# A change to a kernel

A Trainium2 kernel in raw Bass. Each change is traced through the code before it is run; then its result is given, and at the end why.

## The inputs

From the reference program:

~~~python
kernel_name = 'mk_xattn_seq_d4_seqx_r8_dd26f0'
~~~

The reference program's inputs, by name, type and shape:

~~~text
x: float32 [16, 64, 128]
ctx_1024: float32 [16, 64, 128]
itok_BxS_0_255: int32 [16, 64]
mask_BxS2_bf1: bool [16, 64]
L0_xattn_sa_in_w: float32 [384, 128]
L0_xattn_sa_in_b: float32 [384]
L0_xattn_sa_out_w: float32 [128, 128]
L0_xattn_sa_out_b: float32 [128]
L0_xattn_ca_q_w: float32 [128, 128]
L0_xattn_ca_q_b: float32 [128]
L0_xattn_ca_k_w: float32 [128, 128]
L0_xattn_ca_k_b: float32 [128]
L0_xattn_ca_v_w: float32 [128, 128]
L0_xattn_ca_v_b: float32 [128]
L0_xattn_ca_o_w: float32 [128, 128]
L0_xattn_ca_o_b: float32 [128]
L0_xattn_ffn_w1: float32 [512, 128]
L0_xattn_ffn_b1: float32 [512]
L0_xattn_ffn_w2: float32 [128, 512]
L0_xattn_ffn_b2: float32 [128]
L0_xattn_ln1_g: float32 [128]
L0_xattn_ln1_b: float32 [128]
L0_xattn_ln2_g: float32 [128]
L0_xattn_ln2_b: float32 [128]
L0_xattn_ln3_g: float32 [128]
L0_xattn_ln3_b: float32 [128]
L1_xattn_W_state: float32 [128, 128]
L1_xattn_b_state: float32 [128]
L1_xattn_W_token: float32 [128, 128]
L1_xattn_b_token: float32 [128]
L1_xattn_W_out: float32 [128, 128]
L1_xattn_b_out: float32 [128]
L1_xattn_W_upd: float32 [256, 128]
L1_xattn_b_upd: float32 [128]
L1_xattn_ln_gamma: float32 [128]
L1_xattn_ln_beta: float32 [128]
L2_xattn_Wq: float32 [128, 128]
L2_xattn_bq: float32 [128]
L2_xattn_Wk: float32 [128, 128]
L2_xattn_bk: float32 [128]
L2_xattn_Wv: float32 [128, 128]
L2_xattn_bv: float32 [128]
L2_xattn_W1: float32 [512, 128]
L2_xattn_b1: float32 [512]
L2_xattn_W2: float32 [128, 512]
L2_xattn_b2: float32 [128]
L2_xattn_ln_g: float32 [128]
L2_xattn_ln_b: float32 [128]
L3_xattn_gamma_q: float32 [128]
L3_xattn_gamma_kv: float32 [128]
L3_xattn_Wq: float32 [128, 128]
L3_xattn_Wk: float32 [128, 128]
L3_xattn_Wv: float32 [128, 128]
L3_xattn_Wo: float32 [128, 128]
~~~

## The kernel

This version passes the check below. Parts that the changes do not touch are left out, as marked.

~~~python
import concourse.bass as bass
from concourse import mybir
from contextlib import ExitStack
B, T, D, H, DH = 16, 64, 128, 16, 8
TOK = B * T
G = 4
GB = B // G
GT = GB * T
NJ = GT // 128
R = 4
HH = H // R
STRIDE = 4
K16 = T // STRIDE
F_CHUNKS = 4
EPS = 1e-5
EPS_RMS = 1.1920929e-07
EPS_DEN = 1e-6
SCALE = DH ** -0.5
BIG = 1e30
KEY_BIG = 3e38
MATS = ["sa_k", "sa_q", "ident", "center", "sa_v",
        "ca_q", "ca_k", "ca_v", "l1_q", "l1_k", "l1_v", "sa_o", "ca_o", "l1_updT", "l1_updsT", "l1_outT",
        "l2_q", "l2_k", "l2_v", "l3_q", "l3_k", "l3_v", "l3_o",
        "f_w1_0", "f_w1_1", "f_w1_2", "f_w1_3", "f_w2_0", "f_w2_1", "f_w2_2", "f_w2_3",
        "g_w1_0", "g_w1_1", "g_w1_2", "g_w1_3", "g_w2_0", "g_w2_1", "g_w2_2", "g_w2_3"]
SA_MATS, FIRST_MATS, NEXT_MATS = 2, 5, 23
COLS = ["sa_qb", "sa_kb", "ca_qb", "ca_kb", "l1_qb", "l1_kb", "l2_qb", "l2_kb",
# ... lines 28 to 30 left out
SMALL = {"head": (0, 4), "sel": (4, 4), "key": (8, 4), "half_head": (12, 32), "half_head_key": (44, 32), "pos": (76, 2)}
SMALL_N = 78
PATTERNS = ["halves", "later", "earlier"]
ATT = ["sa", "ca", "l1", "l2", "l3"]
MASKS = {"l1": 1, "l2": 2, "l3": 2}
P_UNITS = {"sa": NJ, "ca": 1, "l1": NJ, "l2": NJ, "l3": NJ}
P_SLOTS = 3
KEYS = {"sa": 0, "l1": 1, "l2": 2, "l3": 0}
VALUES = {"sa": 0, "ca": 1, "l1": 2, "l2": 0, "l3": 2}
V_BEFORE = {"l2": "sa", "l3": "l1"}
HEADS = {"sa": 0, "l1": 1, "l2": 0}
N_KEYS, N_HEADS, N_VALUES = 3, 2, 3
WC_OF = {"sa": 0, "ca": 1, "l1_upd": 2, "l1_res": 3, "f": 4, "l1": 8}
ROW_OF = {"sa": 0, "ca": 1, "f": 2, "l1": 3, "l2": 4}
W_BANK = {0: 3, 1: 2, 2: 3, 3: 3, 4: 3}
X_OF = {"x0": 0, "x1": 1, "x2": 0, "x3": 1, "x4": 0, "x5": 1, "x6": 0}
X_FROM = {"x1": "sa", "x2": "ca", "x3": "f", "x4": "l1", "x5": "l2"}
X_IN = {"sa": "x0", "ca": "x1", "f": "x2", "l1": "x3", "l2": "x4", "g": "x5", "l3": "x6"}
X_OUT = {"sa": "x1", "ca": "x2", "f": "x3", "l1": "x4", "l2": "x5"}
OWN = {"q": ["q_kept"], "m": ["m_row"], "av": ["divide"], "flip": ["attT"], "z": ["scale"], "flip_x": ["ln"],
       "h": ["gelu"], "y": ["x6"], "ms": ["floor"], "out": ["fin"], "k": ["k_kept"], "v": ["v_even", "v_odd"],
       "weights": ["weights_kept"], "ctx_rows": ["ctx_normed"]}
def turn_readers(k):
    step, name, g, i = k
    if step == "s":
        return [("max", name, g, 0)]
    return [("exp", name, g, x) for x in range(P_UNITS[name])]
def own_readers(k):
    step, name, g, i = k
    if step == "k" and name == "ca":
        return [("k_heads", name, g, 0)]
    return [(r,) + k[1:] for r in OWN[step]] if step != "av" else [("divide", name, g, 0)]
def timetable():
    jobs, tail = {}, {}
    def add(engine, cost, step, name="", g=0, i=0, after=()):
        after = [k + (0,) * (4 - len(k)) for k in after]
        jobs[step, name, g, i] = (engine, cost * SLOW if engine == "pe" else cost, after)
        return (step, name, g, i)
    groups = range(G)
    for n, (name, t) in enumerate((("x", 3.3), ("w0", 3.7), ("cols", 4.2), ("small", 4.7), ("w1", 5.5), ("x_rest", 7.),
                                   ("patterns", 7.5), ("ctx", 9.5), ("w2", 13), ("w3", 17), ("rest", 20))):
        add(f"load{n}", t, "load", name)
    def load(name):
        return ("load", name, 0, 0)
    w = [None] * 5
    for i, (cost, kept, after) in enumerate(((2.6, .6, [load("w2")]), (2., .6, [load("w3")]), (.8, .3, []),
                                             (3., .7, []), (.3, .5, []))):
        before = {2: [w[0]], 3: [w[2]], 4: [w[3]]}.get(i, [])
        x = add("pe", cost, "weights", "", W_BANK[i], i, after=after + before)
        w[i] = add("dve", kept, "weights_kept", "", W_BANK[i], i, after=[x])
    ones = add("pool", 2.5, "ones", after=[load("w1")])
    consts = add("pool", 1.5, "sel", after=[load("small")])
    patterns = add("pool", 1.5, "patterns", after=[load("patterns")])
    v_base = {}
    for name in ("sa", "ca", "l1"):
        v_base[name] = [add("pool", 3.2 if name != "ca" else .6, "v_base", name, after=[load("small")])]
    v_base["l2"] = v_base["l3"] = []
    km = add("dve", .7, "key_mask", after=[load("rest")])
    bands = [add("dve", 2.8, "band", i=i, after=[load("rest"), load("small")]) for i in range(2)]
    add("dve", .7, "gammas", after=[load("w3")])
    cms = add("act", 2.4, "ctx_ms", after=[load("rest")])
    crs = add("pool", 1.9, "ctx_rs", after=[cms])
    ctx_scaled = add("dve", 1.2, "ctx_scale", after=[crs])
# ... lines 94 to 96 left out
    for name in ATT:
        for g in groups:
            x = [load("x_rest" if g else "x")]
            after = x if name == "sa" else [load("w2"), load("ctx")]
            k_free, v_free = [], []
            if name == "sa":
                k_free, v_free = [load("w0")], [load("w1")]
            if name == "l3":
                after = [("ctx_normed", "", g), ("gammas", "")]
                k_free, v_free = [("t", "sa", g)], [("av", "l1", g, NJ - 1)]
            if name == "l2":
                k_free, v_free = [("s", "sa", g)], [("av", "sa", g, NJ - 1)]
            k = add("pe", .6, "k", name, g, after=after + k_free)
            if name != "ca":
                k = add("act", .42, "k_kept", name, g, after=[k, load("cols")])
            if name != "l3":
                add("dve", .45 if name == "ca" else 1.25, "k_heads", name, g, after=[k, load("small"), load("cols")])
            v = add("pe", .5, "v", name, g, after=after + v_free)
            add("dve", 1.2 if name == "ca" else .6, "v_even", name, g, after=[v] + v_base[name])
            if name != "ca":
                add("act", .6, "v_odd", name, g, after=[v] + v_base[name])
    for g in groups:
        k = load("x_rest" if g else "x")
        def attention(name, k):
            k = add("pe", .6, "q", name, g, after=[k, load("w2" if name != "sa" else "w0")])
            kept = [add("act", .42, "q_kept", name, g, after=[k, load("cols")])]
            heads = [add("dve", 1.25, "q_heads", name, g, after=kept + [load("small")])] if name != "ca" else []
            stacked = kept + [("k_heads", name, g, 0)] if name != "l3" else heads + [("k_kept", name, g, 0)]
            if name == "l1":
                stacked += [km, ones]
            if name == "l2":
                stacked.append(patterns)
            if name == "l3":
                stacked += bands + [patterns]
                sq = add("act", .35, "x_sq", name, g, after=[("x6", "g", g)])
                ms = add("pe", .2, "ms", name, g, after=[sq] + kept)
                floored = [add("dve", .2, "floor", name, g, after=[ms])]
            else:
                floored = []
                s = add("pe", {"ca": .5, "l2": 1.8, "l1": 1.5}.get(name, 1.2), "s", name, g, after=stacked)
                k = add("dve", .7 if name == "ca" else 2.25, "max", name, g, after=[s])
                k = add("dve", .4, "max_parts", name, g, after=[k, ones])
                k = add("pe", .3, "m", name, g, after=[k, ones])
                stacked = [add("act", .4, "m_row", name, g, after=[k]), consts] + heads
                if name != "ca":
                    stacked.append(("k_kept", name, g, 0))
            t = add("pe", {"ca": .5, "l1": 1.9, "l2": 2.1}.get(name, 1.7), "t", name, g, after=stacked)
            k = floored
            for i in range(P_UNITS[name]):
                p = add("act", .65 if name == "ca" else 1.05, "exp", name, g, i, after=[t])
                if name == "l3":
                    p = add("dve", 1.2, "square", name, g, i, after=[p])
                k = [add("pe", .75, "av", name, g, i, after=[p, ("v_even", name, g)] + k
                         + ([("v_odd", name, g)] if name != "ca" else []))]
            k = add("dve", .8, "divide", name, g, after=k)
            k = add("pe", .35, "flip", name, g, after=[k])
            return add("act", .4, "attT", name, g, after=[k])
        def norm(name, k):
            k = add("pe", 2.2 if name == "f" else .95, "z", name, g,
                    after=[k, ("weights_kept", "", W_BANK[4], 4)] + ([("weights_kept", "", W_BANK[1], 1)] if name == "f" else []))
            k = add("act", .62, "var", name, g, after=[k])
            k = add("pool", 1., "rstd", name, g, after=[k])
            k = add("dve", .42, "scale", name, g, after=[k])
            k = add("pe", .35, "flip_x", name, g, after=[k])
            return add("act", .45, "ln", name, g, after=[k])
        def hidden(name, k):
            for i in range(2):
                h = add("pe", .9, "h", name, g, i, after=[k])
                k = add("act", .95, "gelu", name, g, i, after=[h] + (bands + [cms] if name == "f" else []))
            return k
# ... lines 167 to 175 left out
        k = add("pe", 1.1, "out", "", g, after=[k])
        k = add("act", .4, "fin", "", g, after=[k])
        add("sp", .7, "store", "", g, after=[k])
    users = {}
    for k, (_, _, after) in jobs.items():
        for x in after:
            users.setdefault(x, []).append(k)
    def way(k):
        if k not in tail:
            tail[k] = jobs[k][1] + HOP + max([way(u) for u in users.get(k, [])], default=0)
        return tail[k]
    end, free, order, turns, ts, table, own = {}, {}, [], [], [], "exp", {}
    waiting = set(jobs)
    ready = {k for k in waiting if not jobs[k][2]}
    while waiting:
        best = None
        for k in ready:
# ... lines 193 to 199 left out
            if step == "exp":
                u = ts.index(("t", name, g, 0))
                if u >= P_SLOTS:
                    before = ts[u - P_SLOTS]
                    need.append(("av",) + before[1:3] + (P_UNITS[before[1]] - 1,))
            if any(x not in end for x in need):
                continue
            start = max([free.get(engine, 0)] + [end[x] for x in need])
            kind = {"exp": "relu" if name == "l3" else "exp", "gelu": "gelu"}.get(step)
            if kind in ("exp", "gelu") and kind != table:
                start += TABLE_LOAD
            urgency = way(k) - LEAD * g + AHEAD.get(step, 0) + AHEAD.get(f"{step} {name}", 0)
            rank = (start - WORTH * urgency, -urgency, k)
            if best is None or rank < best_rank:
                best, best_rank = (start, k), rank
        start, k = best
        engine, cost, _ = jobs[k]
        free[engine] = start + cost
        if k[0] == "gelu" or k[0] == "exp" and k[1] != "l3":
            table = k[0]
        end[k] = start + cost + (DMA_HOP if engine == "sp" else HOP)
        order.append(k)
        waiting.remove(k)
        ready.remove(k)
        ready |= {u for u in users.get(k, []) if u in waiting and all(x in end for x in jobs[u][2])}
        if k[0] in ("s", "t"):
            turns.append(k)
# ... lines 227 to 231 left out
HOP, DMA_HOP = 0.2, 2.0
LEAD = 5.3
TABLE_LOAD = 1.5
WORTH = 0.0054
SLOW = 1.03
AHEAD = {"out": -159, "flip_x f": 18, "v l3": -57, "q_heads sa": -30, "v l2": -45, "band": -186, "exp l3": 84,
         "ln ca": -54, "av l2": 18, "av l1": -21, "m_row l1": -153, "x_sq l3": -63, "gelu g": 105, "v_even l3": -243,
         "square l3": -201, "flip_x l1": 393, "k l2": -21, "z l2": -15, "divide l3": -237, "s l1": -21, "exp l1": 165,
         "q_heads l2": -105, "z ca": 27, "divide l1": 333, "exp sa": -72, "k_heads l1": -36, "flip sa": 21,
         "scale sa": -48, "v_even sa": -6, "s ca": -6, "ln l2": 36, "av sa": -9, "max_parts l1": 105, "t l3": -30,
         "attT l2": 159, "av l3": -30, "flip l2": -21, "ones": -21, "k_heads sa": 114, "floor l3": -90, "gammas": -21,
         "h g": -6, "attT sa": -24, "ln l1": -45, "flip_x l2": 15, "x6 g": -60, "scale f": 126, "k_kept l3": -90,
         "v_even l1": 6, "k_kept sa": 63, "m_row l2": -21, "q ca": 6, "m l1": -6}
ORDER = timetable()
SEEN, NTH = {}, {}
for k_ in ORDER:
    SEEN[k_[0]] = NTH[k_] = SEEN.get(k_[0], 0) + 1
TURN = [k_ for k_ in ORDER if k_[0] in ("s", "t")]
T_ORDER = [k_ for k_ in ORDER if k_[0] == "t"]
def nth(step, name="", g=0, i=0):
    return NTH[step, name, g, i]
def nth_all(step, name=""):
    return max(n for k, n in NTH.items() if k[:2] == (step, name))
def nth_of_layer(step, name, g, i=0):
    return sum(k[:2] == (step, name) and n <= NTH[step, name, g, i] for k, n in NTH.items())
def own_before(step, name, g, i=0):
    mine = [k for k in ORDER if k[0] in OWN and k[2] == g and not (k[0] == "av" and k[3])]
    n = mine.index((step, name, g, i))
    return [(r[0], NTH[r]) for r in own_readers(mine[n - 1]) if r in NTH] if n else []
def turn_before(step, name, g):
    n = TURN.index((step, name, g, 0))
    return [(r[0], NTH[r]) for r in turn_readers(TURN[n - 1])] if n else []
def last_av(t):
    return ("av",) + t[1:3] + (P_UNITS[t[1]] - 1,)
def build(nc, a, out):
    F, BF = mybir.dt.float32, mybir.dt.bfloat16
    ALU, ACT, AX = mybir.AluOpType, mybir.ActivationFunctionType, mybir.AxisListType
    ctx = ExitStack()
    with ctx:
        def sb(name, shape, dt=F):
            return ctx.enter_context(nc.sbuf_tensor(f"{name}_sb", shape, dt))
        sems = {}
        def sem(name):
            if name not in sems:
                sems[name] = ctx.enter_context(nc.semaphore(name))
            return sems[name]
        W = sb("W", [128, len(MATS), 128])
        V = sb("V", [128, len(COLS)])
        def mat(n):
            return W[:, MATS.index(n), :]
        def col(n):
            return V[:, COLS.index(n):COLS.index(n) + 1]
        x_buf = [sb("xa", [128, TOK]), sb("xb", [128, TOK])]
# ... lines 285 to 289 left out
        x_sq = hid[:, 0, :].rearrange("p (g n) -> p g n", g=G)
        q_kept = sb("q_kept", [128, G, GT])
        q_heads = sb("q_heads", [128, G, HH, GT])
        k_kept = [sb(f"k_kept{i}", [128, G, GT]) for i in range(N_KEYS)]
        k_heads = [sb(f"k_heads{i}", [128, G, HH, GT]) for i in range(N_HEADS)]
        kc_kept = sb("kc_kept", [128, G, GT])
        v_ext = [sb(f"v_ext{i}", [128, 2, G * NJ, H, DH + 1]) for i in range(N_VALUES)]
        probs = sb("probs", [128, P_SLOTS, NJ * 4 * GT])
        attT = sb("attT", [128, G, GT])
        fin = attT
        att = sb("att", [128, G, NJ, 128])
        idx = hid[:, 2, :].bitcast(mybir.dt.int32)
# ... lines 302 to 310 left out
        WC = sb("WC", [128, 9, 128])
# ... lines 312 to 317 left out
        identb = sb("identb", [128, 128], BF)
        small = sb("small", [128, SMALL_N])
        pat = sb("pat", [128, len(PATTERNS), 2, 64])
        patb = sb("patb", [128, len(PATTERNS), 2, 64], BF)
# ... lines 322 to 330 left out
        bank = [ctx.enter_context(nc.psum_tensor(f"bank{g}", [128, 512], F)) for g in range(G)]
        score = ctx.enter_context(nc.psum_tensor("score", [128, 4, 512], F))
        def const(n):
            a0, w = SMALL[n]
            return small[:, a0:a0 + w]
        def pattern(n):
            return patb[:, PATTERNS.index(n), :, :]
        def X(x):
            return x_buf[X_OF[x]]
        def tok(g):
            return slice(g * GT, (g + 1) * GT)
        def rows_of(r, n=32):
            return slice(32 * r, 32 * r + n)
        def of_batch(b):
            return slice(b * T, (b + 1) * T)
        block = ctx.enter_context(nc.Block())
        @block.sync
        def _(sp):
            sp.dma_start(x_buf[0][:, tok(0)], a["xT"][:, tok(0)]).then_inc(sem("x_first"), 16)
            sp.dma_start(W[:, 0:SA_MATS, :], a["mats"][:, 0:SA_MATS, :]).then_inc(sem("w0_loaded"), 16)
            sp.dma_start(V[:], a["cols"]).then_inc(sem("v_loaded"), 16)
            sp.dma_start(small[:], a["small"]).then_inc(sem("small_loaded"), 16)
            sp.dma_start(W[:, SA_MATS:FIRST_MATS, :], a["mats"][:, SA_MATS:FIRST_MATS, :]).then_inc(sem("w1_loaded"), 16)
            sp.dma_start(x_buf[0][:, GT:TOK], a["xT"][:, GT:TOK]).then_inc(sem("x_loaded"), 16)
            sp.dma_start(pat[:].rearrange("p a h n -> p (a h n)"), a["patterns"]).then_inc(sem("pat_loaded"), 16)
            sp.dma_start(ctxT[:], a["ctxT"]).then_inc(sem("ctx_loaded"), 16)
            sp.dma_start(W[:, FIRST_MATS:NEXT_MATS, :], a["mats"][:, FIRST_MATS:NEXT_MATS, :]
                         ).then_inc(sem("w2_loaded"), 16)
            sp.dma_start(W[:, NEXT_MATS:, :], a["mats"][:, NEXT_MATS:, :]).then_inc(sem("w3_loaded"), 16)
            sp.dma_start(cn[:], a["ctx"].rearrange("(n p) d -> p n d", p=128)).then_inc(sem("cn_loaded"), 16)
            sp.dma_start(km_u8[:], a["key_mask"].to_broadcast([128, TOK])).then_inc(sem("km_loaded"), 16)
            sp.dma_start(idx, a["idx"].to_broadcast([128, TOK])).then_inc(sem("idx_loaded"), 16)
            for step, name, g, i in ORDER:
                if step == "store":
                    sp.wait_ge(sem("fin"), nth("fin", "", g))
                    sp.dma_start(out[g * GT:(g + 1) * GT, :].rearrange("(j p) d -> p j d", p=128),
                                 fin[:, g, :].rearrange("p (j d) -> p j d", j=NJ)).then_inc(sem("stored"), 16)
            sp.wait_ge(sem("stored"), 16 * G)
        @block.tensor
        def _(pe):
            def take(step, name, g, i=0):
                for reader, n in own_before(step, name, g, i):
                    pe.wait_ge(sem(reader), n)
                return bank[g]
            def take_turn(step, name, g):
                for reader, n in turn_before(step, name, g):
                    pe.wait_ge(sem(reader), n)
            def mm(o, l, r, start=True, stop=True):
                return pe.matmul(o, l, r, start=start, stop=stop)
            def mm_onto(o, l, r, start):
                return pe.matmul(o, l, r, start=start, stop=True, skip_group_check=True)
            def x_ready(name, g):
                x = X_IN[name]
                if x == "x0":
                    pe.wait_ge(sem("x_loaded" if g else "x_first"), 16)
                elif x == "x6":
                    pe.wait_ge(sem("x6"), nth("x6", "g", g))
                else:
                    pe.wait_ge(sem("ln"), nth("ln", X_FROM[x], g))
            def weights(i):
                o = take("weights", "", W_BANK[i], i)
                if i == 0:
                    pe.wait_ge(sem("w1_loaded"), 16)
                    pe.wait_ge(sem("w2_loaded"), 16)
                    for c, n in enumerate(["sa_o", "ca_o", "l1_updT"]):
                        mm(o[:, c * 128:(c + 1) * 128], mat(n), mat("center"))
                    mm(o[:, 384:512], mat("l1_updsT"), mat("center"), stop=False)
                    last = mm(o[:, 384:512], mat("ident"), mat("center"), start=False)
                elif i == 1:
                    pe.wait_ge(sem("w1_loaded"), 16)
                    pe.wait_ge(sem("w3_loaded"), 16)
                    for c in range(F_CHUNKS):
                        last = mm(o[:, c * 128:(c + 1) * 128], mat(f"f_w2_{c}"), mat("center"))
                elif i == 2:
                    pe.wait_ge(sem("weights_kept"), nth("weights_kept", "", W_BANK[0], 0))
                    pe.wait_ge(sem("v_loaded"), 16)
                    last = mm(o[:, 0:128], mat("l1_outT"), WC[:, WC_OF["l1_upd"], :])
                elif i == 3:
                    pe.wait_ge(sem("weights_kept"), nth("weights_kept", "", W_BANK[2], 2))
                    for name, terms in (("sa", [("sa_vb", WC[:, 0, :]), ("sa_ob", mat("center"))]),
                                        ("ca", [("ca_vb", WC[:, 1, :]), ("ca_ob", mat("center"))]),
                                        ("f", [("f_b2", mat("center"))]),
                                        ("l1", [("l1_tb", WC[:, 8, :]), ("l1_ob", WC[:, WC_OF["l1_upd"], :]),
                                                ("l1_ub", mat("center"))]),
                                        ("l2", [("l2_vb", mat("center"))])):
                        c = ROW_OF[name]
                        for n, (b, m) in enumerate(terms):
                            last = mm(o[:, c:c + 1], m, col(b), start=n == 0, stop=n == len(terms) - 1)
                else:
                    pe.wait_ge(sem("weights_kept"), nth("weights_kept", "", W_BANK[3], 3))
# ... lines 421 to 425 left out
            def source(name, g):
                if name == "sa":
                    pe.wait_ge(sem("x_loaded" if g else "x_first"), 16)
                    return x_buf[0]
                pe.wait_ge(sem("w2_loaded"), 16)
                if name == "l3":
                    pe.wait_ge(sem("ctx_normed"), nth("ctx_normed", g=g))
                    pe.wait_ge(sem("gammas"), 1)
                    return ctxN
                pe.wait_ge(sem("ctx_loaded"), 16)
                return ctxT
            def keys(name, g):
                o = take("k", name, g)
                if name == "sa":
                    pe.wait_ge(sem("w0_loaded"), 16)
                mm(o[:, 0:GT], mat(f"{name}_k"), source(name, g)[:, tok(g)]).then_inc(sem("k"), 1)
            def values(name, g):
                o = take("v", name, g)
                if name == "sa":
                    pe.wait_ge(sem("w1_loaded"), 16)
                src = source(name, g)
                for j in range(NJ):
                    t = g * GT + j * 128
                    last = mm(o[:, j * 128:(j + 1) * 128], src[:, t:t + 128], mat(f"{name}_v"))
                last.then_inc(sem("v"), 1)
            def scores(name, g):
                take_turn("s", name, g)
                pe.wait_ge(sem("q_kept"), nth("q_kept", name, g))
                pe.wait_ge(sem("k_heads"), nth("k_heads", name, g))
                if name == "l1":
# ... lines 456 to 482 left out
            def max_rows(name, g):
                o = take("m", name, g)[:, 0:GT // 2].bitcast(BF)
                pe.wait_ge(sem("max_parts"), nth("max_parts", name, g))
                pe.wait_ge(sem("ones_ready"), 1)
                for j in range(NJ):
                    last = pe.transpose(o[:, j * 128:(j + 1) * 128],
                                        m_part[:, g, j, :, :].rearrange("p r c -> p (r c)"), identb[:, :])
                last.then_inc(sem("m"), 1)
            def scores_t(name, g):
# ... lines 492 to 498 left out
                if name != "ca":
                    pe.wait_ge(sem("q_heads"), nth("q_heads", name, g))
                    pe.wait_ge(sem("k_kept"), nth("k_kept", name, g))
                masks = MASKS.get(name, 0)
                tiles = [(x, r) for x in range(2) for r in range(R)]
                def place(x, r):
                    c = 64 * ((r + x) % 2)
                    return score[c:c + 64, 2 * x + r // 2, :].rearrange("p (j h q) -> p j h q", j=NJ, h=HH)
# ... lines 507 to 567 left out
            def flip(step, name, g, signal):
                o = take(step, name, g)
                pe.wait_ge(sem(signal), nth(signal, name, g))
                for j in range(NJ):
                    last = pe.transpose(o[:, j * 128:(j + 1) * 128], att[:, g, j, :], mat("ident"))
                last.then_inc(sem(step), 1)
            def centred(name, g):
# ... lines 575 to 577 left out
                else:
                    pe.wait_ge(sem("attT"), nth("attT", name, g))
                pe.wait_ge(sem("w1_loaded"), 16)
                pe.wait_ge(sem("weights_kept"), nth("weights_kept", "", W_BANK[4], 4))
# ... lines 582 to 600 left out
            def hidden(name, g, i):
                x_ready(name, g)
                o = take("h", name, g, i)
                for c in range(2):
                    last = mm(o[:, c * GT:(c + 1) * GT], mat(f"{name}_w1_{2 * i + c}"), X(X_IN[name])[:, tok(g)])
                last.then_inc(sem("h"), 1)
            for step, name, g, i in ORDER:
# ... lines 608 to 613 left out
                elif step == "ctx_rows":
                    o = take("ctx_rows", "", g)
                    pe.wait_ge(sem("ctx_scale"), 1)
                    for j in range(NJ):
                        last = pe.transpose(o[:, j * 128:(j + 1) * 128], cn[:, g * NJ + j, :], mat("ident"))
                    last.then_inc(sem("ctx_rows"), 1)
                elif step == "q":
# ... lines 621 to 624 left out
                    o = take("q", name, g)
                    mm(o[:, 0:GT], mat(f"{name}_q"), X(X_IN[name])[:, tok(g)]).then_inc(sem("q"), 1)
                elif step == "s":
                    scores(name, g)
# ... lines 629 to 638 left out
                elif step == "flip_x":
                    flip("flip_x", name, g, "scale")
                elif step == "h":
                    hidden(name, g, i)
                elif step == "y":
                    o = take("y", "g", g)
                    pe.wait_ge(sem("gelu"), nth("gelu", "g", g, 1))
                    for c in range(F_CHUNKS):
                        last = mm(o[:, 0:GT], mat(f"g_w2_{c}"), hid[:, c, tok(g)], start=c == 0,
                                  stop=c == F_CHUNKS - 1)
                    last.then_inc(sem("y"), 1)
                elif step == "ms":
                    o = take("ms", name, g)
                    pe.wait_ge(sem("x_sq"), nth("x_sq", name, g))
                    pe.wait_ge(sem("ones_ready"), 1)
                    for j in range(NJ):
                        last = mm(o[:, j:j + 1], x_sq[:, g, j * 128:(j + 1) * 128], ones_col[:, :])
                    last.then_inc(sem("ms"), 1)
                elif step == "out":
                    o = take("out", "", g)
                    pe.wait_ge(sem("attT"), nth("attT", "l3", g))
                    for j in range(NJ):
                        oj = o[:, j * 128:(j + 1) * 128]
                        mm(oj, X("x6")[:, g * GT + j * 128:g * GT + (j + 1) * 128], mat("ident"), stop=False)
                        last = mm(oj, attT[:, g, j * 128:(j + 1) * 128], mat("l3_o"), start=False)
                    last.then_inc(sem("out"), 1)
        @block.scalar
        def _(act):
            def value_half(name, g):
                act.wait_ge(sem("v"), nth("v", name, g))
                if name in V_BEFORE:
                    act.wait_ge(sem("av"), nth("av", V_BEFORE[name], g, NJ - 1))
                else:
                    act.wait_ge(sem("v_base"), nth("v_base", name))
                src = bank[g][64:128, 0:256].rearrange("p (c e n) -> p c e n", e=2, n=HH * DH)
                for f in range(2):
                    dst = v_ext[VALUES[name]][64 * f:64 * f + 64, 1, g * NJ:(g + 1) * NJ, :, :].rearrange(
                        "p j (a e h) n -> p (j a) e h n", e=2, h=HH)
                    last = act.activation(dst[:, :, 1 - f, :, 0:DH],
                                          src[:, :, 1 - f, :].rearrange("p c (h n) -> p c h n", n=DH), ACT.Copy)
                last.then_inc(sem("v_odd"), 1)
            def exps(name, g, i):
# ... lines 681 to 683 left out
                    act.wait_ge(sem("av"), nth(*last_av(T_ORDER[u - P_SLOTS])))
                if name == "ca":
                    src = score[:, :, :].rearrange("p a (j n) -> p (a j) n", j=NJ)[:, :, 0:T]
                    dst = probs[:, u % P_SLOTS, 0:8 * T].rearrange("p (c q) -> p c q", q=T)
                else:
                    src = score[:, :, i * GT:(i + 1) * GT]
                    dst = probs[:, u % P_SLOTS, i * 4 * GT:(i + 1) * 4 * GT].rearrange("p (a n) -> p a n", a=4)
                if name == "l3":
                    act.activation(dst, src, ACT.Relu).then_inc(sem("exp"), 1)
                else:
                    act.activation(dst, src, ACT.Exp, scale=SCALE).then_inc(sem("exp"), 1)
            act.wait_ge(sem("v_loaded"), 16)
            for step, name, g, i in ORDER:
                if step == "q_kept":
                    act.wait_ge(sem("q"), nth("q", name, g))
                    if name == "l3":
                        last = act.activation(q_kept[:, g, :], bank[g][:, 0:GT], ACT.Copy)
                    else:
                        last = act.activation(q_kept[:, g, :], bank[g][:, 0:GT], ACT.Identity,
                                              bias=col(f"{name}_qb"), scale=1.0)
                    last.then_inc(sem("q_kept"), 1)
                elif step == "k_kept":
                    act.wait_ge(sem("k"), nth("k", name, g))
                    dst = k_kept[KEYS[name]][:, g, :]
                    if name == "l3":
                        act.wait_ge(sem("t"), nth("t", "sa", g))
                        last = act.activation(dst, bank[g][:, 0:GT], ACT.Copy)
                    else:
                        last = act.activation(dst, bank[g][:, 0:GT], ACT.Identity, bias=col(f"{name}_kb"), scale=1.0)
                    last.then_inc(sem("k_kept"), 1)
                elif step == "v_odd":
                    value_half(name, g)
                elif step == "ctx_ms":
                    act.wait_ge(sem("cn_loaded"), 16)
                    for n in range(B // 2):
                        last = act.activation(ctx_sq[:, n, :], cn[:, n, :], ACT.Square,
                                              scale=D ** -0.5, accum_out=cms[:, n:n + 1])
                    last.then_inc(sem("ctx_ms"), 1)
                elif step == "ctx_normed":
                    act.wait_ge(sem("ctx_rows"), nth("ctx_rows", g=g))
                    act.activation(ctxN[:, tok(g)], bank[g][:, 0:GT], ACT.Copy).then_inc(sem("ctx_normed"), 1)
                elif step == "m_row":
                    act.wait_ge(sem("m"), nth("m", name, g))
                    act.activation(m_row[:, g, :], bank[g][:, 0:GT // 2].bitcast(BF), ACT.Copy
                                   ).then_inc(sem("m_row"), 1)
                elif step == "exp":
                    exps(name, g, i)
                elif step == "attT":
                    act.wait_ge(sem("flip"), nth("flip", name, g))
                    act.activation(attT[:, g, :], bank[g][:, 0:GT], ACT.Copy).then_inc(sem("attT"), 1)
                elif step == "var":
                    act.wait_ge(sem("z"), nth("z", name, g))
                    for j in range(NJ):
                        last = act.activation(att[:, g, j, :], bank[g][:, j * 128:(j + 1) * 128], ACT.Square,
                                              scale=D ** -0.5, accum_out=var[:, g, j:j + 1])
                    last.then_inc(sem("var"), 1)
                elif step == "ln":
                    act.wait_ge(sem("flip_x"), nth("flip_x", name, g))
                    act.activation(X(X_OUT[name])[:, tok(g)], bank[g][:, 0:GT], ACT.Identity,
                                   bias=col(f"{name}_lb"), scale=col(f"{name}_lg")).then_inc(sem("ln"), 1)
                elif step == "gelu":
                    act.wait_ge(sem("h"), nth("h", name, g, i))
                    if name == "f" and i == 0:
                        act.wait_ge(sem("band"), 2)
                    for c in range(2):
                        cc = 2 * i + c
                        last = act.activation(hid[:, cc, tok(g)], bank[g][:, c * GT:(c + 1) * GT], ACT.Gelu,
                                              bias=col(f"{name}_b1_{cc}"), scale=1.0)
                    last.then_inc(sem("gelu"), 1)
                elif step == "x_sq":
                    act.wait_ge(sem("x6"), nth("x6", "g", g))
                    act.activation(x_sq[:, g, :], X("x6")[:, tok(g)], ACT.Square, scale=D ** -0.5
                                   ).then_inc(sem("x_sq"), 1)
                elif step == "fin":
                    act.wait_ge(sem("out"), nth("out", "", g))
                    act.activation(fin[:, g, :], bank[g][:, 0:GT], ACT.Copy).then_inc(sem("fin"), 1)
        @block.vector
        def _(dve):
            def weights_kept(i):
                dve.wait_ge(sem("weights"), nth("weights", "", W_BANK[i], i))
                o = bank[W_BANK[i]]
                if i < 2:
                    last = dve.tensor_copy(WC[:, 4 * i:4 * i + 4, :].rearrange("p a n -> p (a n)"), o[:, :])
                elif i == 2:
                    last = dve.tensor_copy(WC[:, 8, :], o[:, 0:128])
                elif i == 3:
                    dve.tensor_copy(row_part[:, 0, :], o[:, 0:5]).then_inc(sem("row_part"), 1)
                    dve.wait_ge(sem("row_part"), 1)
                    dve.tensor_tensor(row_rest[:], o[:, 0:5], row_part[:, 0, :], ALU.subtract).then_inc(sem("row_part"), 1)
                    dve.wait_ge(sem("row_part"), 2)
                    dve.tensor_copy(row_part[:, 1, :], row_rest[:]).then_inc(sem("row_part"), 1)
                    dve.wait_ge(sem("row_part"), 3)
                    last = dve.tensor_tensor(row_part[:, 2, :], row_rest[:], row_part[:, 1, :], ALU.subtract)
                else:
                    last = dve.tensor_copy(rows[:], o[0:3, 0:320].bitcast(BF))
                last.then_inc(sem("weights_kept"), 1)
            def keys_by_head(name, g):
                dve.wait_ge(sem("small_loaded"), 16)
                if name == "ca":
                    dve.wait_ge(sem("k"), nth("k", name, g))
                    dve.wait_ge(sem("v_loaded"), 16)
                    k = bank[g][:, 0:GT].rearrange("p (x c) -> p x c", c=STRIDE)
                    dve.scalar_tensor_tensor(kc_kept[:, g, :].rearrange("p (x c) -> p x c", c=STRIDE), k, col("ca_kb"),
                                             const("head").unsqueeze(1).to_broadcast([128, GT // STRIDE, STRIDE]),
                                             ALU.add, ALU.mult).then_inc(sem("k_heads"), 1)
                    return
                if name == "l2":
                    dve.wait_ge(sem("s"), nth("s", "sa", g))
                dve.wait_ge(sem("k_kept"), nth("k_kept", name, g))
                dve.tensor_tensor(k_heads[HEADS[name]][:, g, :, :],
                                  k_kept[KEYS[name]][:, g, :].unsqueeze(1).to_broadcast([128, HH, GT]),
                                  const("head").unsqueeze(2).to_broadcast([128, HH, GT]), ALU.mult
                                  ).then_inc(sem("k_heads"), 1)
            def queries_by_head(name, g):
                dve.wait_ge(sem("q_kept"), nth("q_kept", name, g))
                dve.wait_ge(sem("small_loaded"), 16)
                last = dve.tensor_tensor(q_heads[:, g, :, :], q_kept[:, g, :].unsqueeze(1).to_broadcast([128, HH, GT]),
                                         const("head").unsqueeze(2).to_broadcast([128, HH, GT]), ALU.mult)
                last.then_inc(sem("q_heads"), 1)
            def value_half(name, g):
                dve.wait_ge(sem("v"), nth("v", name, g))
                if name in V_BEFORE:
                    dve.wait_ge(sem("av"), nth("av", V_BEFORE[name], g, NJ - 1))
                else:
                    dve.wait_ge(sem("v_base"), nth("v_base", name))
                for x in range(2) if name == "ca" else (0,):
                    src = bank[g][64 * x:64 * x + 64, 0:256].rearrange("p (c e n) -> p c e n", e=2, n=HH * DH)
                    for f in range(2):
                        e = (f + x) % 2
                        dst = v_ext[VALUES[name]][64 * f:64 * f + 64, x, g * NJ:(g + 1) * NJ, :, :].rearrange(
                            "p j (a e h) n -> p (j a) e h n", e=2, h=HH)[:, :, e, :, 0:DH]
                        v = src[:, :, e, :].rearrange("p c (h n) -> p c h n", n=DH)
                        if name == "ca":
                            last = dve.tensor_tensor(dst, v, const("key")[64 * x:64 * x + 64, :].unsqueeze(1).unsqueeze(3)
                                                     .to_broadcast([64, 2 * NJ, HH, DH]), ALU.mult)
                        else:
                            last = dve.tensor_copy(dst, v)
                last.then_inc(sem("v_even"), 1)
            def band_half(i):
                dve.wait_ge(sem("idx_loaded"), 16)
                dve.wait_ge(sem("small_loaded"), 16)
                pos = const("pos")[:, i:i + 1]
                n = 2 * (nth("band", i=i) - 1)
                if n:
                    dve.wait_ge(sem("band"), 1)
                dve.tensor_scalar(dist, idx, pos, None, ALU.subtract).then_inc(sem("distance"), 1)
                dve.wait_ge(sem("distance"), n + 1)
                dve.tensor_tensor(dist, dist, dist, ALU.mult).then_inc(sem("distance"), 1)
                dve.wait_ge(sem("distance"), n + 2)
                dve.tensor_scalar(band[:, i, :], dist, 1.0, -BIG, ALU.is_gt, ALU.mult).then_inc(sem("band"), 1)
            def maxima(name, g):
                dve.wait_ge(sem("s"), nth("s", name, g))
                o = m_col[:, g, :, :, :]
                if name == "ca":
                    src = score[:, :, :].rearrange("p r (j n) -> p (r j) n", j=NJ)[:, :, 0:T].rearrange(
                        "p c (k h) -> p c h k", h=HH)
                    o = o.rearrange("p r j h -> p (r j) h")
                else:
                    src = score[:, :, :].rearrange("p r (c k) -> p (r c) k", k=T)
                    o = o.rearrange("p r j h -> p (r j h)")
                dve.tensor_reduce(o, src, AX.X, ALU.max).then_inc(sem("max"), 1)
            def max_parts(name, g):
                dve.wait_ge(sem("max"), nth("max", name, g))
                dve.wait_ge(sem("ones_ready"), 1)
                src = m_col[:, g, :, :, :].rearrange("p r j h -> p j r h")
                dve.tensor_scalar(m_part[:, g, :, :, 0:HH], src, -1.0, None, ALU.mult).then_inc(sem("max_hi"), 1)
                dve.wait_ge(sem("max_hi"), nth("max_parts", name, g))
                dve.tensor_tensor(m_part[:, g, :, :, HH:2 * HH], src, m_part[:, g, :, :, 0:HH], ALU.add
                                  ).then_inc(sem("max_parts"), 1)
            def divide(name, g):
                src = bank[g][:, 0:NJ * 144].rearrange("p (h n) -> p h n", n=DH + 1)
                rd = rden[:, g, :, :].rearrange("p j h -> p (j h)")
                dve.wait_ge(sem("av"), nth("av", name, g, P_UNITS[name] - 1))
                den = src[:, :, DH]
                if name == "l3":
                    dve.wait_ge(sem("floor"), nth("floor", name, g))
                    dve.tensor_tensor(rden[:, g, :, :], den.rearrange("p (j h) -> p j h", j=NJ),
                                      floor[:, g, :].unsqueeze(2).to_broadcast([128, NJ, H]),
                                      ALU.max).then_inc(sem("den_floored"), 1)
                    dve.wait_ge(sem("den_floored"), nth_of_layer("divide", name, g))
# ... lines 864 to 869 left out
            for step, name, g, i in ORDER:
# ... lines 871 to 899 left out
                elif step == "scale":
                    dve.wait_ge(sem("rstd"), nth("rstd", name, g))
                    dve.tensor_tensor(att[:, g, :, :], bank[g][:, 0:GT].rearrange("p (j d) -> p j d", j=NJ),
                                      rstd[:, g, :].unsqueeze(2).to_broadcast([128, NJ, 128]), ALU.mult
                                      ).then_inc(sem("scale"), 1)
                elif step == "x6":
                    dve.wait_ge(sem("y"), nth("y", "g", g))
# ... lines 907 to 918 left out
        def _(pool):
            pool.memset(half[:], -0.5).then_inc(sem("half_ready"), 1)
            for step, name, g, i in ORDER:
                if step == "ones":
                    pool.memset(ones[:], 1.0)
                    pool.memset(ones_row[:], 1.0)
                    pool.memset(ones_col[:], 1.0)
                    pool.memset(m_part[:], 0.0)
                    pool.wait_ge(sem("w1_loaded"), 16)
                    pool.tensor_copy(identb[:], mat("ident")).then_inc(sem("ones_ready"), 1)
                elif step == "sel":
                    pool.wait_ge(sem("small_loaded"), 16)
                    pool.tensor_copy(sel[:], const("sel").unsqueeze(2).to_broadcast([128, HH, 64])).then_inc(sem("sel"), 1)
                    pool.tensor_copy(sel_ca[:], const("sel").unsqueeze(1).to_broadcast([128, K16, HH])
                                     ).then_inc(sem("sel"), 1)
                elif step == "patterns":
                    pool.wait_ge(sem("pat_loaded"), 16)
                    pool.tensor_copy(patb[:].rearrange("p a h n -> p (a h n)"), pat[:].rearrange("p a h n -> p (a h n)")
                                     ).then_inc(sem("patterns"), 1)
                elif step == "v_base":
                    ve = v_ext[VALUES[name]]
                    pool.wait_ge(sem("small_loaded"), 16)
                    pool.memset(ve[:], 0.0).then_inc(sem("v_zero"), 1)
                    pool.wait_ge(sem("v_zero"), nth("v_base", name))
                    mask = const("half_head_key" if name == "ca" else "half_head").rearrange("p (x h) -> p x h", x=2)
                    pool.tensor_copy(ve[:, :, :, :, DH], mask.unsqueeze(2).to_broadcast([128, 2, G * NJ, H])
                                     ).then_inc(sem("v_base"), 1)
                elif step == "ctx_rs":
                    pool.wait_ge(sem("half_ready"), 1)
                    pool.wait_ge(sem("ctx_ms"), 1)
                    pool.tensor_scalar(cmse[:], cms[:], EPS_RMS, None, ALU.add).then_inc(sem("ctx_ms_eps"), 1)
                    pool.wait_ge(sem("ctx_ms_eps"), 1)
                    pool.tensor_tensor(crs[:], cmse[:], half[:], ALU.pow).then_inc(sem("ctx_rs"), 1)
                elif step == "rstd":
                    pool.wait_ge(sem("half_ready"), 1)
                    pool.wait_ge(sem("var"), nth("var", name, g))
                    pool.tensor_scalar(vare[:, g, :], var[:, g, :], EPS, None, ALU.add).then_inc(sem("var_eps"), 1)
                    pool.wait_ge(sem("var_eps"), nth("rstd", name, g))
                    pool.tensor_tensor(rstd[:, g, :], vare[:, g, :], half[:, 0:NJ], ALU.pow
                                       ).then_inc(sem("rstd"), 1)
# ... lines 959 to 973 left out
    small = np.zeros((128, SMALL_N), np.float32)
# ... lines 975 to 980 left out
def kernel(**inp):
# ... lines 982 to 984 left out
    def arr(n):
        return np.asarray(inp[n])
# ... lines 987 to 1024 left out
    small, patterns = constants()
# ... lines 1026 to 1038 left out
    a = {n: nc.dram_tensor(f"in_{n}", x.shape, mybir.dt.from_np(x.dtype), kind="ExternalInput").ap()
         for n, x in arrays.items()}
    out = nc.dram_tensor("out", (TOK, D), mybir.dt.float32, kind="ExternalOutput").ap()
# ... lines 1042 to 1045 left out
~~~

## The check

Each version is built for the chip and then run in the instruction-level simulator with its race detector on. The run must end, and the outputs must be finite and agree with the reference within bounds. A version can fail by a data race, a semaphore race, a deadlock, NaN or inf, wrong values, a read of memory that it has not written, or a refusal by the build. The simulator fills memory that was never written with NaN and refuses most reads of bytes that still belong to an earlier tile. The race detector takes semaphore waits and drains, with what follows from them, as order. Queue order serves between TensorE's matmuls and transposes, except in the row-tile case below; on another engine it does not order a compute instruction's write after an earlier compute instruction's read, whatever the distance. It also counts as data races, when nothing orders them, two engines on one PSUM bank and 32-partition quadrant, reads included; two matmuls from different row tiles of one tiling mode into one bank and quadrant; and two Pool instructions in which different Q7 cores both read or both write the same 16 partitions, the cores being counted from each operand's start partition. A wait on an engine's compute instruction covers its earlier compute instructions. Most reads of SBUF or PSUM bytes last written under another tensor's name are refused, padding included.

## Change 1, to the kernel above

~~~diff
--- before.py
+++ after.py
@@ -59,6 +59,8 @@
     step, name, g, i = k
     if step == "k" and name == "ca":
         return [("k_heads", name, g, 0)]
+    if step == "q" and name == "l3":
+        return [("q_heads", name, g, 0)]
     return [(r,) + k[1:] for r in OWN[step]] if step != "av" else [("divide", name, g, 0)]
 def timetable():
     jobs, tail = {}, {}
@@ -119,8 +121,8 @@
         k = load("x_rest" if g else "x")
         def attention(name, k):
             k = add("pe", .6, "q", name, g, after=[k, load("w2" if name != "sa" else "w0")])
-            kept = [add("act", .42, "q_kept", name, g, after=[k, load("cols")])]
-            heads = [add("dve", 1.25, "q_heads", name, g, after=kept + [load("small")])] if name != "ca" else []
+            kept = [add("act", .42, "q_kept", name, g, after=[k, load("cols")])] if name != "l3" else []
+            heads = [add("dve", 1.25, "q_heads", name, g, after=(kept or [k]) + [load("small")])] if name != "ca" else []
             stacked = kept + [("k_heads", name, g, 0)] if name != "l3" else heads + [("k_kept", name, g, 0)]
             if name == "l1":
                 stacked += [km, ones]
@@ -362,10 +364,11 @@
             sp.dma_start(idx, a["idx"].to_broadcast([128, TOK])).then_inc(sem("idx_loaded"), 16)
             for step, name, g, i in ORDER:
                 if step == "store":
-                    sp.wait_ge(sem("fin"), nth("fin", "", g))
-                    sp.dma_start(out[g * GT:(g + 1) * GT, :].rearrange("(j p) d -> p j d", p=128),
-                                 fin[:, g, :].rearrange("p (j d) -> p j d", j=NJ)).then_inc(sem("stored"), 16)
-            sp.wait_ge(sem("stored"), 16 * G)
+                    for j in range(NJ):
+                        t = g * GT + j * 128
+                        sp.wait_ge(sem("fin"), NJ * (nth("fin", "", g) - 1) + j + 1)
+                        sp.dma_start(out[t:t + 128, :], fin[:, g, j * 128:(j + 1) * 128]).then_inc(sem("stored"), 16)
+            sp.wait_ge(sem("stored"), 16 * G * NJ)
         @block.tensor
         def _(pe):
             def take(step, name, g, i=0):
@@ -660,8 +663,7 @@
                     for j in range(NJ):
                         oj = o[:, j * 128:(j + 1) * 128]
                         mm(oj, X("x6")[:, g * GT + j * 128:g * GT + (j + 1) * 128], mat("ident"), stop=False)
-                        last = mm(oj, attT[:, g, j * 128:(j + 1) * 128], mat("l3_o"), start=False)
-                    last.then_inc(sem("out"), 1)
+                        mm(oj, attT[:, g, j * 128:(j + 1) * 128], mat("l3_o"), start=False).then_inc(sem("out"), 1)
         @block.scalar
         def _(act):
             def value_half(name, g):
@@ -696,12 +698,8 @@
             for step, name, g, i in ORDER:
                 if step == "q_kept":
                     act.wait_ge(sem("q"), nth("q", name, g))
-                    if name == "l3":
-                        last = act.activation(q_kept[:, g, :], bank[g][:, 0:GT], ACT.Copy)
-                    else:
-                        last = act.activation(q_kept[:, g, :], bank[g][:, 0:GT], ACT.Identity,
-                                              bias=col(f"{name}_qb"), scale=1.0)
-                    last.then_inc(sem("q_kept"), 1)
+                    act.activation(q_kept[:, g, :], bank[g][:, 0:GT], ACT.Identity, bias=col(f"{name}_qb"), scale=1.0
+                                   ).then_inc(sem("q_kept"), 1)
                 elif step == "k_kept":
                     act.wait_ge(sem("k"), nth("k", name, g))
                     dst = k_kept[KEYS[name]][:, g, :]
@@ -755,8 +753,10 @@
                     act.activation(x_sq[:, g, :], X("x6")[:, tok(g)], ACT.Square, scale=D ** -0.5
                                    ).then_inc(sem("x_sq"), 1)
                 elif step == "fin":
-                    act.wait_ge(sem("out"), nth("out", "", g))
-                    act.activation(fin[:, g, :], bank[g][:, 0:GT], ACT.Copy).then_inc(sem("fin"), 1)
+                    for j in range(NJ):
+                        act.wait_ge(sem("out"), NJ * (nth("out", "", g) - 1) + j + 1)
+                        act.activation(fin[:, g, j * 128:(j + 1) * 128], bank[g][:, j * 128:(j + 1) * 128], ACT.Copy
+                                       ).then_inc(sem("fin"), 1)
         @block.vector
         def _(dve):
             def weights_kept(i):
@@ -795,9 +795,14 @@
                                   const("head").unsqueeze(2).to_broadcast([128, HH, GT]), ALU.mult
                                   ).then_inc(sem("k_heads"), 1)
             def queries_by_head(name, g):
-                dve.wait_ge(sem("q_kept"), nth("q_kept", name, g))
+                if name == "l3":
+                    dve.wait_ge(sem("q"), nth("q", name, g))
+                    src = bank[g][:, 0:GT]
+                else:
+                    dve.wait_ge(sem("q_kept"), nth("q_kept", name, g))
+                    src = q_kept[:, g, :]
                 dve.wait_ge(sem("small_loaded"), 16)
-                last = dve.tensor_tensor(q_heads[:, g, :, :], q_kept[:, g, :].unsqueeze(1).to_broadcast([128, HH, GT]),
+                last = dve.tensor_tensor(q_heads[:, g, :, :], src.unsqueeze(1).to_broadcast([128, HH, GT]),
                                          const("head").unsqueeze(2).to_broadcast([128, HH, GT]), ALU.mult)
                 last.then_inc(sem("q_heads"), 1)
             def value_half(name, g):
~~~

### Trace

1. The hunks in order.
 - `own_readers`: the owner step `q` of layer l3 now names `q_heads` as the reader of bank[g], instead of `q_kept`.
 - `attention` in the timetable: no `q_kept` job for l3; `q_heads` l3 follows `q`; `ms` l3 loses its `kept` predecessor.
 - SP store: one DMA per 128-token half, waiting on `fin` counts scaled by NJ; final wait 16 * G * NJ.
 - PE `out`: one increment of `out` per j instead of one per group.
 - ACT `q_kept`: the l3 branch is gone.
 - ACT `fin`: one wait, one copy and one increment per j, bank[g] into `fin` (alias of attT).
 - DVE `queries_by_head`: l3 reads bank[g][:, 0:GT] after `q`, not q_kept.

2. Constants: GB = 4, GT = 256, NJ = 2. Each `bank[g]` is [128, 512] fp32, 2048 bytes per partition, one PSUM bank over all four quadrants. TOK = 1024, so G * NJ = 8 stores.

3. Who holds bank[g] after `q` l3? The PE writes columns 0:256 and increments `q`. The DVE executes `dve.wait_ge(sem("q"), nth("q", name, g))` and reads the columns. The next owner in bank g calls `take`, whose `own_before` returns `("q_heads", NTH[...])`, since ("q_heads", "l3", g, 0) exists in NTH. The PE therefore waits until the DVE has read. The line `return [("q_heads", name, g, 0)]` closes this.

4. Can `ms` l3 now move before `q` l3, and does that break anything? Its predecessor is only `x_sq`, which follows `x6`. If `ms` comes first, `take("ms")` waits for the reader of the preceding owner, and `take("q")` waits for `floor`, the reader named by `"ms": ["floor"]`, if `ms` is the immediately preceding owner. If `ms` comes second, it waits for `q_heads`. `av` unit 0 follows `floored`, so `ms` stays before `av`. No cycle arises: `floor` needs only `ms`, and `q_heads` only `q` and the small constants. The scheduler lines that apply ownership are partly left out; the printed predecessors give no cycle.

5. Is the new DVE operand legal? `tensor_tensor` takes bank[g] with an inserted broadcast dimension and `const("head")` from SBUF. The Trainium skill's PSUM page allows a VectorE instruction at most one tensor input from PSUM; there is exactly one. The output q_heads is fp32 in SBUF. The former l3 path was an fp32 `Copy` into q_kept, so the values stay equal.

6. Does writing q_heads[:, g] for l3 overtake the read by `t` of l2? `q` l3 waits `x6`, which follows `y`, `gelu`, `h` and the layer norm after l2, and that norm follows l2's attention. The DVE waits on `q` l3, and PE matmuls complete in program order, so the earlier `t` has finished. Closed by the wait on `q`.

7. Does anything still ask for q_kept of l3? The printed `scores` wait applies to layers with an `s` step, and l3 has none. The printed part of `scores_t` waits on `q_heads` and `k_kept`. The head of `scores_t` is partly left out; nothing printed looks up the missing job. Counts of `q_kept` for the other layers come from ORDER and shrink together with the increments.

8. The `out` counts. For the group whose `out` is first, n = 1: PE increments to 1 after j = 0 and to 2 after j = 1. ACT waits `NJ * (1 - 1) + 0 + 1` = 1, then 2. A third group, n = 3, gives 5 and 6; the last, n = 4, gives 7 and 8. All increments come from the PE in order, so no other increment meets these waits. The thresholds are right as counts.

9. What does threshold 1 permit? The PE queue for one group holds, in order:
 - j = 0: two matmuls into bank[g][:, 0:128], the second incrementing `out` to 1;
 - j = 1: two matmuls into bank[g][:, 128:256], the second incrementing `out` to 2.

 There is no PE wait between j = 0 and j = 1. ACT passes at 1 and reads `bank[g][:, j * 128:(j + 1) * 128]` for j = 0. Do the disjoint columns separate the accesses? Columns 0:128 occupy bytes 0 to 511 and columns 128:256 bytes 512 to 1023, both in the same 2 KiB bank, on all 128 partitions.

 The Trainium skill's PSUM page says that a TensorE write and a ScalarE read on one bank and quadrant at once raise a collision, also when their columns are disjoint. The check counts exactly this as a data race.

10. Is there some other order between ACT's j = 0 copy and the PE's j = 1 matmuls? The PE side would have to precede the copy, or the copy would have to precede the PE side. ACT has waited only for count 1, which covers j = 0 and earlier work. The PE waits for neither `fin` nor anything ACT does after count 1; its last wait is on `attT` and those in `take`, before j = 0. Neither direction exists. In the former code a single increment after j = 1 put both matmul pairs before the read. The finding is an unordered PE write and ACT read of one bank in all four quadrants, for every group.

11. Does `fin` overwrite attT too early? `fin = attT`. ACT's j = 0 copy writes attT[:, g, 0:128], read by the PE's j = 0 matmul, which count 1 covers. The j = 1 matmul reads attT[:, g, 128:256], disjoint SBUF bytes. The SBUF alias closes.

12. Stores. For n = 1, SP waits `fin` at 1 and 2, matching ACT's two increments; for n = 4, 7 and 8. Each DMA moves [128, 128] into rows t to t + 127; t runs 0, 128 up to 896. `stored` reaches 16 * 8 = 128, equal to the final wait. Nothing waits on an intermediate value of `stored`.

13. Weighing: the direct PSUM read by the DVE closes through `own_readers`, and the store and semaphore counts agree. The split `out`/`fin` handshake leaves the j = 1 matmuls and the j = 0 copy unordered in bank[g], on every schedule. No printed line suggests an earlier build refusal or deadlock. The expected first failure is a data race report for a PSUM bank conflict between TensorE and ScalarE.

Verdict before the run: it fails with a data race (chance of passing: 3 in 100).

### Result

The version failed with a data race.

~~~text
PsumBankConflict: PSUM bank conflict (core 0): Activation READ(bank0) and the earlier PE WRITE(bank0) both use PSUM bank 0, partitions 0-31, and nothing orders them: the earlier instruction is PE instruction #2816 and engine Activation is only synchronized with PE instructions through #2814.
Prior Instruction I-3640 :  PE Matmult out=[dt.float32@bank0_set+128:[[512, 128], [1, 128]]] in=[dt.float32@W_sb_set+2816:[[4992, 128], [1, 128]], dt.float32@attT_sb_set+128:[[1024, 128], [1, 128]]] start_tensor_calc=False stop_tensor_calc=True tile_size=(128, 128) tile_position=(0, 0)  update:S[out]++1
Current Instruction I-4345 : ACT Activation wait:S[out]>=1 out=[dt.float32@attT_sb_set:[[1024, 128], [1, 128]]] in=[dt.float32@bank0_set:[[512, 128], [1, 128]], 0, 1, 0] func=ActivationFunctionType.Copy  update:S[fin]++1
~~~

## Trying a fix

Steps 9 and 10 found it: PE #2816 is the j = 1 matmul incrementing `out`, and `S[out]>=1` covers PE only through #2814. Activation must wait for the group's whole count, `NJ * nth("out", "", g)`, before reading bank0; the split copies and stores can stay.

~~~diff
--- before.py
+++ after.py
@@ -754,6 +754,6 @@
                                    ).then_inc(sem("x_sq"), 1)
                 elif step == "fin":
+                    act.wait_ge(sem("out"), NJ * nth("out", "", g))
                     for j in range(NJ):
-                        act.wait_ge(sem("out"), NJ * (nth("out", "", g) - 1) + j + 1)
                         act.activation(fin[:, g, j * 128:(j + 1) * 128], bank[g][:, j * 128:(j + 1) * 128], ACT.Copy
                                        ).then_inc(sem("fin"), 1)
~~~

The wait becomes 2, 4, 6 or 8, which both increments of that group complete, so all four matmuls precede either copy. PE waits for nothing from those copies, so no cycle arises. `fin` still rises twice per group, as SP expects, and `out` is each bank's last printed owner. The remaining risk is a second fault behind the first, in the direct l3 query read or in left-out lines. Chance of passing: 88 in 100.

The patched version passed the check.

The patched version passed the check and was not run on a chip. The patch cures the fault: both halves' matmuls now come before either copy. It gives up the start of the first copy during the second half's matmuls, which one bank cannot allow. The separate copies and stores stay, while no printed wait stops at the first increment of `out` in each pair any more; it only counts towards the pair's whole. The DVE's direct read of bank[g] passed too, though no run tested it alone.

## Why change 1 failed

The rule, from the check's text and the Trainium skill's PSUM page, is that the accesses of two engines to PSUM, here a TensorE write and a ScalarE read, need an order per bank and quadrant, reads included, whatever columns they use. Before the change the single increment after both halves gave that order.

A chip would be exposed too: that page reports PSUM_COLLISION, and mostly wrong read data, for such a pair when their accesses overlap in time. This kernel on a chip: not run.

The trace in hindsight. The forecast was right, and steps 9 and 10 decided it. The recount agrees: `out` and `fin` reach 8, `stored` reaches 128, and the halves hold bytes 0 to 511 and 512 to 1023. Step 4 rested partly on the left-out scheduler lines, and step 7 on the left-out head of `scores_t`. The patched version was built and ran to its end, so the missing `q_kept` job of l3 breaks no lookup. It keeps the DVE read of bank[g] for l3 and the new reader in `own_readers`; their pass holds for the simulator only.

To carry over. When one completion signal is split so that a reader can start on the first part of a PSUM tile, check whether the writer's later parts share a bank and any 32-partition quadrant with the part being read; there, disjoint columns do not separate the accesses of two engines, reads included.
